# A change to a kernel

A Trainium2 kernel in raw Bass. Each change is traced through the code before it is run; then its result is given, and at the end why.

## The inputs

From the reference program:

~~~python
kernel_name = 'mk_early_fusion_d1_tok_img256_r4_9ddec7'
~~~

The reference program's inputs, by name, type and shape:

~~~text
x: float32 [8, 3, 64, 64]
txt: float32 [8, 77, 64]
L0_tok_ln1_g: float32 [192]
L0_tok_ln1_b: float32 [192]
L0_tok_W1: float32 [192, 64]
L0_tok_b1: float32 [64]
L0_tok_ln2_g: float32 [64]
L0_tok_ln2_b: float32 [64]
L0_tok_Wp1: float32 [64, 64]
L0_tok_bp1: float32 [64]
L0_tok_lnp_g: float32 [64]
L0_tok_lnp_b: float32 [64]
L0_tok_Wp2: float32 [64, 64]
L0_tok_bp2: float32 [64]
L0_attn_x_mix: float32 [6, 64]
L0_attn_W_r: float32 [64, 64]
L0_attn_W_k: float32 [64, 64]
L0_attn_W_v: float32 [64, 64]
L0_attn_W_o: float32 [64, 64]
L0_attn_A_w: float32 [64, 64]
L0_attn_B_w: float32 [64, 64]
L0_attn_b_w: float32 [64]
L0_attn_A_a: float32 [64, 64]
L0_attn_B_a: float32 [64, 64]
L0_attn_b_a: float32 [64]
L0_attn_A_g: float32 [64, 128]
L0_attn_B_g: float32 [128, 64]
L0_attn_k_k: float32 [64]
L0_attn_k_a: float32 [64]
L0_attn_r_k: float32 [64]
L0_attn_gn_w: float32 [64]
L0_attn_gn_b: float32 [64]
L0_ffn_Wg: float32 [64, 8]
L0_ffn_bg: float32 [8]
L0_ffn_bias: float32 [8]
L0_ffn_W1: float32 [8, 64, 128]
L0_ffn_b1: float32 [8, 128]
L0_ffn_W2: float32 [8, 128, 64]
L0_ffn_b2: float32 [8, 64]
~~~

## The kernel

This version passes the check below. Parts that the changes do not touch are left out, as marked.

~~~python
from contextlib import ExitStack
import numpy as np
import concourse.bass as bass
from concourse import mybir
F32 = mybir.dt.float32
F32R = mybir.dt.float32r
ALU = mybir.AluOpType
ACT = mybir.ActivationFunctionType
AX = mybir.AxisListType
P = 128
D = 64
BATCH = 8
G = 2
J = 4
C = 32
# ... lines 16 to 20 left out
NIMG = IMG // C
NTXT = -(-TXT // C)
NCH = 3 * NIMG + NTXT
NU = 1 + NIMG + NTXT
E = 8
EH = 128
T = 3
# ... lines 28 to 34 left out
def columns(*widths):
    at, out = 0, {}
    for name, width in widths:
        out[name] = slice(at, at + width)
        at += width
    return out, at
CONST, NCONST = columns(("ident", P), ("masks", 2 * P), ("suffix", P), ("m1", P),
# ... lines 42 to 45 left out
COLS, NCOLS = columns(("ln1_g", 2), ("ln1_b", 2), ("ln2_g", 1), ("ln2_b", 1), ("lnp_g", 1), ("lnp_b", 1),
                      ("mix", 6), ("b1e", E))
# ... lines 48 to 55 stand in the diff
    su = (same & (i[:, None] < i[None, :])).astype(np.float32)
    iu = (same & (i[:, None] <= i[None, :])).astype(np.float32)
# ... lines 58 to 72 left out
    t[:, CONST["fold"]] = np.tile(np.eye(D), (2, 1))
# ... lines 74 to 79 left out
def build(nc, patches, text, consts, pick, rows, cols, tokw, attw, w1, w2, out):
    ctx = ExitStack()
    with ctx:
        def sb(name, shape, dt=F32):
            return ctx.enter_context(nc.sbuf_tensor(name, shape, dt))
        def sem(name):
            return ctx.enter_context(nc.semaphore(name))
# ... lines 87 to 93 left out
        def const(name):
            return KC[:, CONST[name]]
# ... lines 96 to 100 left out
        def pairs(ap):
            return ap.rearrange("p (g d) -> p g d", g=2)
# ... lines 103 to 124 left out
        def two(name, shape, dt=F32):
            return [sb(f"{name}{s}", shape, dt) for s in range(2)]
# ... lines 127 to 137 left out
        KN = two("KN", [P, G, D])
        RR = two("RR", [P, G, D])
        T1 = two("T1", [P, G, D])
        K2 = two("K2", [P, G, D])
        B2 = two("B2", [P, G, D])
        MM = SQ
        BON = two("BON", [P, G, 1])
# ... lines 145 to 155 stand in the diff
        VB = two("VB", [P, G, J, D])
        QT = two("QT", [P, G, P])
# ... lines 158 to 171 stand in the diff
        CF = sb("CF", [P, GROUPS * Q, E])
        st2 = sb("st2", [P, Q, 6])
# ... lines 174 to 198 left out
        PS = ctx.enter_context(nc.psum_tensor("PS", [P, 8, 512], F32))
        def sems(names):
            return [sem(n) for n in names.split()]
        l_patch, l_text, l_ident, l_const, l_pick, l_rows, l_cols, l_tokw, l_attw, l_w1, l_w2 = sems(
            "l_patch l_text l_ident l_const l_pick l_rows l_cols l_tokw l_attw l_w1 l_w2")
        var_ready, rs_ready, xh_ready, tr_ready, nt_ready, mm_ready, zh_ready, zt_ready = sems(
            "var_ready rs_ready xh_ready tr_ready nt_ready mm_ready zh_ready zt_ready")
        dve0, pool0 = sems("dve0 pool0")
        memsets, xtr_ready, xt_dve, xt_act, w_rounded, w_rest, pick_ready, mix_ready, aab_ready, xhd_ready = sems(
            "memsets xtr_ready xt_dve xt_act w_rounded w_rest pick_ready mix_ready aab_ready xhd_ready")
        (proj_ready, hid_ready, rk_ready, th_ready, sgt_ready, sg_ready, za_ready, ta_ready, wg_ready,
         tw_ready, w_ready, cum_ready, ex_ready, ss_ready, rn_ready, hat_ready, kp_ready, ft_ready, ftc_ready,
         l_ready, p1t_ready, p1_ready) = sems(
# ... lines 212 to 225 stand in the diff
             "mv2_ready rs2_ready og_ready ogt_ready ogtc_ready att_ready mv3_ready rs3_ready xn_ready "
             "x1_ready rank_ready xr_ready xd_ready x2t_ready xhl_ready lg_ready ls_ready pex_ready "
             "cf_ready cr_ready cp_ready ct_ready ctc_ready")
        z_ready, c_ready, relu_done, hc_done, y_done, y_sum, ys_ready, fin_ready, fin_done, stored = sems(
            "z_ready c_ready relu_done hc_done y_done y_sum ys_ready fin_ready fin_done stored")
        dve2, pool2 = sems("dve2 pool2")
        block = ctx.enter_context(nc.Block())
        class Chain:
# ... lines 234 to 241 left out
            def link(self, ins):
                self.wait(self.mark(ins))
        SLOT = [0, 1, 2, 1, 2, 1] + list(range(NU - NTXT, NU))
        HQ = [2 * (k % NIMG) for k in range(3 * NIMG)] + [2 * NIMG + 2 * t for t in range(NTXT)]
        def skip(*_):
            pass
        def level(r, li, levels):
            return r * levels + li + 1
        SLOTS = ((NU - 2, NU - 1), (0, 1), (2, 3))
        def bank(s, i):
            return PS[:, 3 * s + i, :]
# ... lines 253 to 265 stand in the diff
            factors()
# ... lines 267 to 310 left out
            tlt(0, 3, 1)
            tlt(0, 3, 0)
            out(0, 0)
# ... lines 314 to 319 stand in the diff
            keep(1, 0)
            gates(1, 0)
            keep(1, 1)
# ... lines 323 to 344 left out
            lt(1, 3, 0)
            lt(1, 3, 1)
            tlt(1, 3, 0)
# ... lines 348 to 374 stand in the diff
            lt(2, 2, 0)
            lt(2, 2, 1)
            tlt(2, 2, 0)
            tlt(2, 2, 1)
            lt(2, 3, 0)
            tlt(2, 3, 0)
# ... lines 381 to 417 stand in the diff
            centre(2)
# ... lines 419 to 474 left out
        def _(sp):
# ... lines 476 to 479 left out
            sp.dma_start(W1raw, w1).then_inc(l_w1, 16)
# ... lines 481 to 488 left out
        def _(pool):
            c0 = Chain(pool, pool0)
# ... lines 491 to 501 left out
            def rsqrt0(i, tiles):
# ... lines 503 to 505 left out
                nc.gpsimd.tensor_tensor(rs0[:, t, :], rs0[:, t, :], half[:, 0:len(tiles)].unsqueeze(2), ALU.pow)\
                    .then_inc(rs_ready, 1)
            def patch():
# ... lines 509 to 523 stand in the diff
            c1 = Chain(pool, pool1)
            def block(dst, src):
                return nc.gpsimd.tensor_tensor(dst, src.to_broadcast([P, J, D]),
                                               const("block").rearrange("p (j d) -> p j d", j=J), ALU.mult)
# ... lines 528 to 531 left out
            def lora(r, s):
# ... lines 533 to 538 left out
                nc.gpsimd.tensor_tensor(RR[s][:, :, :], RK[s][:, :, 0, :], row("r_k"), ALU.mult)\
                    .then_inc(rr_ready, 1)
            def cum(r, s):
# ... lines 542 to 545 left out
                last.then_inc(vb_ready, 1)
            def gates(r, s):
                pool.wait_ge(k2_ready, 2 * r + (s + 1))
                pool.wait_ge(ex_ready, 2 * r + (s + 1))
# ... lines 550 to 572 stand in the diff
                    .then_inc(done, 1)
            def stats(i):
                pool.wait_ge(mv2_ready, i + 1)
                rsqrt(mv2, ve2, rs2, GN_EPS, rs2_ready)
            def att(i):
# ... lines 578 to 584 stand in the diff
            act.dma_start(HT[:, 4:10, :], text).then_inc(l_text, 16)
# ... lines 586 to 588 left out
            act.dma_start(pickraw, pick).then_inc(l_pick, 16)
            def texts():
                act.wait_ge(xtr_ready, 1)
                src = PS[:, 0:2, :].rearrange("p b n -> p (b n)").rearrange("p (q j c) -> p q j c", j=J, c=C)
# ... lines 593 to 597 left out
            def factors():
                act.wait_ge(l_pick, 16)
                copy(PK[:, :], pickraw).then_inc(pick_ready, 1)
                act.wait_ge(l_w1, 16)
                copy(W1h[:, :], W1raw).then_inc(w_rounded, 1)
            def image(i):
# ... lines 604 to 606 left out
                if i == 5:
                    act.wait_ge(tr_ready, 4)
                    act.wait_ge(memsets, 1)
                    src = PS[:, 7, :].rearrange("p (q j c) -> p q j c", j=J, c=C)
                    for u, q in ((0, 0), (1, 2), (2, 0)):
                        copy(XT[D:P, u, :, :, 1:C], src[D:P, q:q + 2, :, 0:C - 1])
# ... lines 613 to 623 stand in the diff
                act.wait_ge(proj_ready, 2 * r + (s + 1))
                copy(RK[s][:, :, :, :].rearrange("p g w d -> p (g w d)"), bank(s, 0)).then_inc(rk_ready, 1)
# ... lines 626 to 636 left out
            def cum(r, s):
                act.wait_ge(cum_ready, 2 * r + (s + 1))
                if r:
# ... lines 640 to 668 stand in the diff
            def split(i):
                act.wait_ge(xn_ready, i + 1)
                copy(XD[:, :, 0, :], XN[:, :, :]).then_inc(xr_ready, 1)
            def feat(i, h):
# ... lines 673 to 676 left out
            def rank(i):
                act.wait_ge(ls_ready, i + 1)
                nc.scalar.activation(PX[:, :, :], LS[:, :, :], ACT.Exp).then_inc(pex_ready, 1)
            def parts(i):
                act.wait_ge(cf_ready, i + 1)
                copy(CP[:, :, 0, :].bitcast(F32R), CF[:, i * Q:(i + 1) * Q, :]).then_inc(cr_ready, 1)
            def weights(i, h):
# ... lines 684 to 694 left out
            def total(u):
                act.wait_ge(y_sum, u + 1)
                if u:
# ... lines 698 to 704 stand in the diff
            V = nc.vector
            TT, TS, STT = V.tensor_tensor, V.tensor_scalar, V.scalar_tensor_tensor
            c0 = Chain(dve, dve0)
# ... lines 708 to 749 left out
            def factors():
# ... lines 751 to 757 left out
                src = PS[:, 0:2, :].rearrange("p b n -> p (b n)").rearrange("p (q j c) -> p q j c", j=J, c=C)
# ... lines 759 to 769 left out
            def image(i):
# ... lines 771 to 779 left out
                if i == 1:
                    TS(nT0[:, :, :], features, col("ln2_g"), col("ln2_b"), ALU.mult, ALU.add).then_inc(nt_ready, 1)
                if i == 3:
                    TS(nT0[:, :, :], features, lnpH[:, 0:1], lnpH[:, 1:2], ALU.mult, ALU.add).then_inc(zh_ready, 1)
                    dve.wait_ge(zh_ready, 1)
                    dve.wait_ge(zt_ready, 1)
                    STT(nT0[:, :, :], th0[:, :, :], 1.0, nT0[:, :, :], ALU.add, ALU.mult).then_inc(nt_ready, 1)
# ... lines 787 to 790 left out
                if i == 5:
                    side_by_side(IMAGE, n0, 5).then_inc(xh_ready, 1)
                    dve.wait_ge(tr_ready, 4)
                    src = PS[:, 7, :].rearrange("p (q j c) -> p q j c", j=J, c=C)
# ... lines 795 to 801 left out
            def proj(r, s):
                dve.wait_ge(rk_ready, 2 * r + (s + 1))
                TT(ZA[s][:, :, :], RK[s][:, :, 3, :], row("b_a"), ALU.add).then_inc(za_ready, 1)
# ... lines 805 to 807 left out
                V.tensor_reduce(SS[s][:, :, :], SQ[s][:, :, :], AX.X, ALU.add).then_inc(ss_ready, 1)
            def lora(r, s):
                dve.wait_ge(tw_ready, 2 * r + (s + 1))
                TS(LW[s][:, :, :], TWd[s][:, :, :], DECAY / 2, DECAY / 2, ALU.mult, ALU.add).then_inc(w_ready, 1)
            def cum(r, s):
# ... lines 813 to 817 left out
                STT(K2[s][:, :, :], T1[s][:, :, :], 1.0, RK[s][:, :, 1, :], ALU.add, ALU.mult)\
                    .then_inc(k2_ready, 1)
# ... lines 820 to 822 left out
                dve.wait_ge(k2_ready, 2 * r + (s + 1))
                dve.wait_ge(rr_ready, 2 * r + (s + 1))
                mm = c1.mark(TT(MM[s][:, :, :], RR[s][:, :, :], K2[s][:, :, :], ALU.mult))
                c1.wait(kn[s])
                b2[s] = c1.mark(STT(B2[s][:, :, :], TA[s][:, :, :], 1.0, KN[s][:, :, :], ALU.add, ALU.mult))
                c1.wait(mm)
                bon[s] = c1.mark(V.tensor_reduce(BON[s][:, :, :], MM[s][:, :, :], AX.X, ALU.add))
            def hats(r, s):
                if r == 1:
# ... lines 832 to 845 stand in the diff
                dve.wait_ge(wg_ready, 2 * r + (s + 1))
# ... lines 847 to 854 left out
                TT(kept[:, :, ARC["GB"]].rearrange("p u (g d) -> p (u g) d", g=G), gate, VBN[s][:, :, :],
                   ALU.mult).then_inc(gb_ready, 1)
            def products(r, s):
                dve.wait_ge(l_const, 16)
                dve.wait_ge(l_ident, 16)
                masks = const("masks")
                for g in range(G):
                    dve.wait_ge(l_ready, 4 * r + (2 * s + g + 1))
                    last = TT(AT[s][:, g, :], bank(s, 2 - g)[:, 0:P], masks[:, 0:P], ALU.mult)
                c1.link(last)
                c1.link(TT(QA[s][:, :, :], AT[s][:, :, :], twice(const("m1")), ALU.mult))
# ... lines 866 to 877 stand in the diff
                    .then_inc(ysb_ready[s], 1)
            def tlt(r, li, s):
                if li < 3:
                    dve.wait_ge(pp_ready[s], level(r, li, 3))
                    TT(flat(PI[s][:, :, :]), flat(PI[s][:, :, :]), bank(s, 2)[:, 0:G * P], ALU.add)\
                        .then_inc(pu_ready[s], 1)
                dve.wait_ge(qq_ready[s], level(r, li, 4))
# ... lines 885 to 901 stand in the diff
                    last = V.bn_stats(st[:, q, :], src(q))
                m.link(last)
                for q in range(Q):
                    last = V.bn_aggr(mv[:, q, :], st[:, q, :])
                last.then_inc(done, 1)
# ... lines 907 to 913 stand in the diff
                for q in range(Q):
                    last = STT(X1[:, q, :], OO[:, i * Q + q, :], mv2[:, q, 0:1], arch(i, q, "GW"),
                               ALU.subtract, ALU.mult)
                last.then_inc(x1_ready, 1)
            def heads(i):
# ... lines 919 to 923 left out
            def att(i):
# ... lines 925 to 931 left out
            def split(i):
# ... lines 933 to 936 left out
                TT(XN[:, :, :], XN[:, :, :], rs3[:, :, :].to_broadcast([P, Q, D]), ALU.mult).then_inc(xn_ready, 1)
            def rest(i):
                dve.wait_ge(xn_ready, i + 1)
                dve.wait_ge(xr_ready, i + 1)
                TT(XD[:, :, 1, :], XN[:, :, :], XD[:, :, 0, :].bitcast(F32), ALU.subtract).then_inc(xd_ready, 1)
            def per_tile(ap):
                return ap.to_broadcast([P, Q, E])
            def rank(i):
# ... lines 945 to 951 left out
                TT(LS[:, :, :], LG[:, :, :], per_tile(M1[:, :, :]), ALU.subtract).then_inc(ls_ready, 1)
# ... lines 953 to 958 left out
                V.tensor_reduce(RKs[:, :, :].unsqueeze(3), D2[:, :, :, :], AX.X, ALU.add).then_inc(rank_ready, 1)
            def choose(i):
# ... lines 961 to 965 left out
                TT(CF[:, i * Q:(i + 1) * Q, :], PM[:, :, :], per_tile(RC[:, :, :]), ALU.mult).then_inc(cf_ready, 1)
            def parts(i):
# ... lines 968 to 980 left out
            def fold(u):
                dve.wait_ge(fin_ready, u + 1)
                h = H1[:, u * HALF:(u + 1) * HALF, :]
# ... lines 984 to 990 stand in the diff
        def _(pe):
            mm = nc.tensor.matmul
            def transpose(dst, src):
# ... lines 994 to 1037 left out
            masks = const("masks")
            def tile(t, g):
                return t[:, g * P:(g + 1) * P]
            def proj(r, s):
# ... lines 1042 to 1047 left out
                if r:
                    pe.wait_ge(p1_ready, 2 * (r - 1) + (s + 1))
                    pe.wait_ge(gb_ready, 2 * (r - 1) + (s + 1))
# ... lines 1051 to 1066 left out
            def cum(r, s):
# ... lines 1068 to 1072 left out
                for g in range(G):
                    last = mm(bank(s, 0)[g * D:(g + 1) * D, 3 * P:3 * P + J], LW[s][:, g, :], const("seq"),
                              start=True, stop=True)
# ... lines 1076 to 1106 stand in the diff
                    mm(bank(s, 1)[:, P + g * D:P + (g + 1) * D], LKT[s][:, g, 1, :], RK[s][:, g, 2, :],
                       start=True, stop=True)
                    last = mm(bank(s, 1)[g * D:(g + 1) * D, 2 * P:4 * P], KP[s][:, g, :],
                              VB[s][:, g, :, :].rearrange("p j d -> p (j d)"), start=True, stop=True)
                last.then_inc(lvov_ready, 1)
# ... lines 1112 to 1118 stand in the diff
                    last = mm(bank(s, 2)[:, g * P:(g + 1) * P], AT[s][:, g, :], PI[s][:, g, :],
                              start=True, stop=True)
                last.then_inc(y_ready[s], 1)
            def tlt(r, li, s):
                pe.wait_ge(q_ready[s], level(r, li, 5))
                pe.wait_ge(ysb_ready[s], level(r, li, 4))
                if li == 0:
                    pe.wait_ge(lv_ready, 2 * r + (s + 1))
# ... lines 1127 to 1134 left out
                last.then_inc(qq_ready[s], 1)
            def out(r, s):
# ... lines 1137 to 1188 stand in the diff
                                     OG[:, G * c:G * (c + 1), :].rearrange("p g d -> p (g d)"))
                last.then_inc(ogt_ready, 1)
            def att(i):
# ... lines 1192 to 1196 left out
            def feat(i, h):
# ... lines 1198 to 1206 left out
            def rank(i):
# ... lines 1208 to 1212 left out
            def weights(i, h):
# ... lines 1214 to 1226 left out
            def experts(u, v):
                if u == 0 and v == 0:
                    pe.wait_ge(w_rounded, 1)
                    pe.wait_ge(w_rest, 1)
                    pe.wait_ge(pick_ready, 1)
# ... lines 1232 to 1237 left out
                for e in (2 * v, 2 * v + 1):
# ... lines 1239 to 1243 left out
                    mm(z, W1l[:, e * EH:(e + 1) * EH], xhl, start=False, stop=True).then_inc(z_ready, 1)
# ... lines 1245 to 1262 left out
            def fold(u):
# ... lines 1264 to 1266 left out
                for t in range(HALF):
                    last = mm(PS[:, FIN_BANK, t * D:(t + 1) * D], YS[:, t * P:(t + 1) * P], const("fold"),
# ... lines 1269 to 1275 stand in the diff
    import concourse.bacc as _bacc
    from concourse import mybir as _mybir
# ... lines 1278 to 1327 left out
~~~

## The check

Each version is built for the chip and then run in the instruction-level simulator with its race detector on. The run must end, and the outputs must be finite and agree with the reference within bounds. A version can fail by a data race, a semaphore race, a deadlock, NaN or inf, wrong values, a read of memory that it has not written, or a refusal by the build. The simulator fills memory that was never written with NaN and refuses most reads of bytes that still belong to an earlier tile.

## Change 1, to the kernel above

~~~diff
--- before.py
+++ after.py
@@ -48,8 +48,8 @@
 TOKW, NTOKW = columns(("W1", 2 * D), ("Wp1", P), ("Wp2", P))
 ATTW, NATTW = columns(("rkv", 3 * D), ("A_w", D), ("A_g", P), ("A_aT", P), ("B_a", D), ("B_w", D), ("B_g", D),
                       ("W_o", 2 * D), ("Wg", E), ("b2", P))
-ARC, NARC = columns(("U", P), ("Wf", G * P), ("OV", P), ("H", 2 * P), ("GW", P), ("GB", P), ("Bp", G * J * D),
-                    ("LrbT", 2 * P), ("Rf", G * P), ("E", J))
+ARC, NARC = columns(("OV", P), ("H", J * D), ("GW", P), ("GB", P), ("T", J * P), ("Rf", G * P))
+BLK = J * D
 def constants():
     i = np.arange(P)
     same = (i[:, None] // C) == (i[None, :] // C)
@@ -145,11 +145,11 @@
         VBN = T1
         EX = two("EX", [P, 3, G, D])
         NN = two("NN", [P, G, D])
-        HA = [two(f"HA{i}_", [P, G, D]) for i in range(2)]
+        LVHA = [two(f"LVHA{i}_", [P, 2, G, D]) for i in range(2)]
         HAT = two("HAT", [P, 3, G, D])
-        BP = two("BP", [P, G, D])
+        BP = [two(f"BP{i}_", [P, G, D]) for i in range(2)]
         KP = two("KP", [P, G, D])
-        FA = two("FA", [P, 2, P])
+        FA = [two(f"FA{i}_", [P, 2, P]) for i in range(2)]
         FZ = two("FZ", [P, G, 2, P])
         AT = two("AT", [P, G, P])
         LKT = two("LKT", [P, G, 2, P])
@@ -158,14 +158,16 @@
         PI = two("PI", [P, G, P])
         YI = two("YI", [P, G, P])
         QA = YI
-        LV = two("LV", [P, G, D])
+        EJ = [two(f"EJ{i}_", [P, J]) for i in range(2)]
+        BL = two("BL", [P, G, BLK + P])
+        UW = [t[:, :, :].rearrange("p g (w d) -> p g w d", w=2) for t in PI]
+        UB = [t[:, :, :, :].rearrange("p g w t -> p g (w t)").rearrange("p g (j d) -> p g j d", j=J) for t in LKT]
+        DE = [t[:, :, :].rearrange("p g t -> p (g t)").rearrange("p (j d) -> p j d", j=J) for t in YI]
+        HO = two("HO", [P, BLK + P])
         ARCH = sb("ARCH", [P, NU, NARC])
-        W1raw = ARCH[:, 0, ARC["OV"].start:ARC["OV"].start + E * EH]
-        pickraw = ARCH[0:2 * E, 1, ARC["OV"].start:ARC["OV"].start + E * P]
+        W1raw = ARCH[:, 0, 0:E * EH]
+        pickraw = ARCH[0:2 * E, 1, 0:E * P]
         ST = two("ST", [P, J * D])
-        ES = sb("ES", [P, J * D])
-        EHs = sb("EHs", [P, J * D])
-        SA = sb("SA", [P, G, D])
         OO = sb("OO", [P, NCH * G, D])
         H1 = sb("H1", [P, NCH * G, D])
         XHL = [sb(f"XHL{i}", [P, Q, P], F32R) for i in range(GROUPS)]
@@ -212,14 +214,15 @@
              "proj_ready hid_ready rk_ready th_ready sgt_ready sg_ready za_ready ta_ready wg_ready "
              "tw_ready w_ready cum_ready ex_ready ss_ready rn_ready hat_ready kp_ready ft_ready ftc_ready "
              "l_ready p1t_ready p1_ready")
-        (lvov_ready, lv_ready, uw_ready, vb_ready,
-         arch_act, arch_dve, arch_pool, bp_ready, rr_ready, k2_ready, rf_ready, gb_ready, dve1, pool1) = sems(
-             "lvov_ready lv_ready uw_ready vb_ready "
-             "arch_act arch_dve arch_pool bp_ready rr_ready k2_ready rf_ready gb_ready dve1 pool1")
+        (lvov_ready, lv_ready, uw_ready, uwc_ready, vb_ready, ub_ready, de_ready, fold_ready, hov_ready, hoc_ready,
+         t_ready,
+         lrb_ready, bpb_ready, bp_ready, rr_ready, k2_ready, gb_ready, blocks, dve1, pool1) = sems(
+             "lvov_ready lv_ready uw_ready uwc_ready vb_ready ub_ready de_ready fold_ready hov_ready hoc_ready "
+             "t_ready "
+             "lrb_ready bpb_ready bp_ready rr_ready k2_ready gb_ready blocks dve1 pool1")
         y_ready, ysb_ready, pp_ready, pu_ready, qq_ready, q_ready = (
             sems(f"{n}0 {n}1") for n in ("y_ready", "ysb_ready", "pp_ready", "pu_ready", "qq_ready", "q_ready"))
-        s_ready, sap_ready, sa_ready, ops_ready, sps_ready, eh_ready, es_ready, oo_ready = sems(
-            "s_ready sap_ready sa_ready ops_ready sps_ready eh_ready es_ready oo_ready")
+        s_ready, ops_ready, sps_ready, oo_ready = sems("s_ready ops_ready sps_ready oo_ready")
         (mv2_ready, rs2_ready, og_ready, ogt_ready, ogtc_ready, att_ready, mv3_ready, rs3_ready, xn_ready,
          x1_ready, rank_ready, xr_ready, xd_ready, x2t_ready, xhl_ready, lg_ready, ls_ready, pex_ready,
          cf_ready, cr_ready, cp_ready, ct_ready, ctc_ready) = sems(
@@ -253,13 +256,17 @@
         def wide(r, s):
             return PS[:, 6 + s, :] if r else bank(s, 1)
         DONE = {u: 2 * r + s + 1 for r, us in enumerate(SLOTS) for s, u in enumerate(us)}
+        LAST = NU - 1
+        STEPS = NCH - 1
+        def without(u, r, s):
+            return 2 * r + s + 1 - (2 * r + s + 1 >= DONE[u])
         IMAGE, TEXT = range(4), range(4, 10)
         SCAN_BANK, Z_BANK, C_BANK, Y_BANK, FIN_BANK = (6, 7), (3, 4), (5, 0), 1, 2
         OUT_BANK = (2, 1, 7)
         FFN_BANK = (2, 6, 7)
         def run(patch=skip, texts=skip, factors=skip, image=skip, proj=skip, lora=skip, cum=skip, hats=skip,
-                gates=skip, products=skip, keep=skip, turn=skip, apply=skip, lt=skip, tlt=skip, out=skip,
-                scan_a=skip, scan_b=skip, stats=skip, centre=skip, heads=skip, att=skip, split=skip, rest=skip,
+                gates=skip, products=skip, keep=skip, turn=skip, apply=skip, lt=skip, tlt=skip, out=skip, fuse=skip,
+                step=skip, read=skip, stats=skip, centre=skip, heads=skip, att=skip, split=skip, rest=skip,
                 feat=skip, rank=skip, choose=skip, parts=skip, weights=skip, experts=skip, total=skip, fold=skip):
             patch()
             texts()
@@ -314,6 +321,8 @@
             hats(1, 0)
             out(0, 1)
             hats(1, 1)
+            fuse(0, 0)
+            fuse(0, 1)
             products(1, 0)
             products(1, 1)
             turn(1, 0)
@@ -348,27 +357,27 @@
             tlt(1, 3, 1)
             out(1, 0)
             hats(2, 0)
+            out(1, 1)
             hats(2, 1)
+            fuse(1, 0)
             gates(2, 0)
+            fuse(1, 1)
             gates(2, 1)
-            out(1, 1)
             products(2, 0)
             products(2, 1)
             turn(2, 0)
             turn(2, 1)
             keep(2, 0)
-            scan_a(0)
             keep(2, 1)
             apply(2, 0)
             lt(2, 0, 0)
             apply(2, 1)
-            scan_b(0)
             lt(2, 0, 1)
             tlt(2, 0, 0)
-            scan_a(1)
+            step(1)
             tlt(2, 0, 1)
             lt(2, 1, 0)
-            scan_b(1)
+            read(1)
             lt(2, 1, 1)
             tlt(2, 1, 0)
             tlt(2, 1, 1)
@@ -381,37 +390,38 @@
             lt(2, 3, 1)
             out(2, 0)
             tlt(2, 3, 1)
-            scan_a(2)
             out(2, 1)
-            scan_b(2)
-            scan_a(3)
-            scan_b(3)
-            scan_a(4)
+            fuse(2, 0)
+            step(2)
+            read(2)
             stats(0)
+            step(3)
             centre(0)
-            scan_b(4)
+            fuse(2, 1)
+            read(3)
+            step(4)
             heads(0)
-            scan_a(5)
+            read(4)
+            step(5)
             att(0)
-            scan_b(5)
-            scan_a(6)
+            read(5)
+            step(6)
+            stats(1)
             split(0)
-            stats(1)
+            read(6)
+            centre(1)
             rest(0)
-            scan_b(6)
+            step(7)
             feat(0, 0)
-            centre(1)
-            scan_a(7)
+            read(7)
             feat(0, 1)
             heads(1)
             rank(0)
-            scan_b(7)
+            read(8)
             choose(0)
             att(1)
-            scan_a(8)
             split(1)
             parts(0)
-            scan_b(8)
             weights(0, 0)
             stats(2)
             rest(1)
@@ -509,15 +519,20 @@
                 rsqrt0(0, IMAGE)
             def texts():
                 rsqrt0(1, TEXT)
-                for name in ("Wf", "Rf"):
-                    w = ARC[name]
-                    c0.link(nc.gpsimd.memset(ARCH[0:D, :, w.start + P:w.stop], 0.0))
-                    c0.link(nc.gpsimd.memset(ARCH[D:P, :, w.start:w.start + P], 0.0))
-                nc.gpsimd.memset(ST[0][:, :], 0.0).then_inc(memsets, 1)
-                pool.wait_ge(memsets, 2)
             def factors():
                 pool.wait_ge(w_rounded, 1)
                 nc.gpsimd.tensor_tensor(W1l[:, :], W1raw, W1h[:, :].bitcast(F32), ALU.subtract).then_inc(w_rest, 1)
+                pool.wait_ge(w_rest, 1)
+                pool.wait_ge(pick_ready, 1)
+                w = ARC["Rf"]
+                t = ARCH[:, :, ARC["T"]].rearrange("p u (j g d) -> p u j g d", j=J, g=G)
+                for u in range(1, LAST):
+                    nc.gpsimd.memset(t[0:D, u, :, 1, :], 0.0)
+                c0.link(nc.gpsimd.memset(ARCH[0:D, :, w.start + P:w.stop], 0.0))
+                for u in range(1, LAST):
+                    nc.gpsimd.memset(t[D:P, u, :, 0, :], 0.0)
+                nc.gpsimd.memset(ARCH[D:P, :, w.start:w.start + P], 0.0).then_inc(blocks, 1)
+                pool.wait_ge(blocks, 1)
             def image(i):
                 if i % 2 == 0:
                     rsqrt0(2 + i // 2, IMAGE)
@@ -550,23 +565,38 @@
                 nc.gpsimd.tensor_tensor(KP[s][:, :, :], K2[s][:, :, :], EX[s][:, 2, :, :], ALU.mult)\
                     .then_inc(kp_ready, 1)
                 pool.wait_ge(bp_ready, 2 * r + (s + 1))
-                for g in range(G):
-                    w = ARC["Bp"].start + g * J * D
-                    last = block(ARCH[:, SLOTS[r][s], w:w + J * D].rearrange("p (j d) -> p j d", j=J),
-                                 BP[s][:, g:g + 1, :])
-                last.then_inc(arch_pool, 1)
+                if r:
+                    pool.wait_ge(fold_ready, 2 * (r - 1) + (s + 1))
+                for g in range(G):
+                    last = block(BL[s][:, g, 0:BLK].rearrange("p (j d) -> p j d", j=J),
+                                 BP[r % 2][s][:, g:g + 1, :])
+                last.then_inc(bpb_ready, 1)
+            def fuse(r, s):
+                u = SLOTS[r][s]
+                if u not in (0, LAST):
+                    pool.wait_ge(qq_ready[s], level(r, 3, 4))
+                    nc.gpsimd.tensor_tensor(DE[s], const("fold").unsqueeze(1).to_broadcast([P, J, D]),
+                                            EJ[r % 2][s][:, :].unsqueeze(2).to_broadcast([P, J, D]), ALU.mult)\
+                        .then_inc(de_ready, 1)
+                pool.wait_ge(uwc_ready, 2 * r + (s + 1))
+                if u != LAST:
+                    for g in range(G):
+                        last = block(UB[s][:, g, :, :], UW[s][:, g, 0:1, :])
+                    last.then_inc(ub_ready, 1)
+                pool.wait_ge(hoc_ready, 2 * r + (s + 1))
+                pool.wait_ge(lv_ready, 2 * r + (s + 1))
+                arch = ARCH[:, u, :]
+                ov = arch[:, ARC["OV"]]
+                if u == 0:
+                    nc.gpsimd.tensor_tensor(arch[:, ARC["H"]], arch[:, ARC["H"]], HO[s][:, P:], ALU.add)
+                    nc.gpsimd.tensor_tensor(OO[:, 0:G, :].rearrange("p g d -> p (g d)"), ov, HO[s][:, 0:P], ALU.add)\
+                        .then_inc(hov_ready, 1)
+                elif u == LAST:
+                    nc.gpsimd.tensor_tensor(ov, ov, HO[s][:, 0:P], ALU.add).then_inc(hov_ready, 1)
+                else:
+                    both = arch[:, ARC["OV"].start:ARC["H"].stop]
+                    nc.gpsimd.tensor_tensor(both, both, HO[s][:, :], ALU.add).then_inc(hov_ready, 1)
             c2 = Chain(pool, pool2)
-            def scan_a(k):
-                if k:
-                    pool.wait_ge(s_ready, k)
-                u = SLOT[k]
-                pool.wait_ge(arch_act, DONE[u])
-                nc.gpsimd.tensor_tensor(ES[:, :].rearrange("p (j d) -> p j d", j=J),
-                                        ST[k % 2][:, :].rearrange("p (j d) -> p j d", j=J),
-                                        ARCH[:, u, ARC["E"]].unsqueeze(2).to_broadcast([P, J, D]), ALU.mult)\
-                    .then_inc(es_ready, 1)
-                pool.wait_ge(es_ready, k + 1)
-                nc.gpsimd.tensor_tensor(EHs[:, :], ES[:, :], ARCH[:, u, ARC["H"]], ALU.add).then_inc(eh_ready, 1)
             def rsqrt(mv, ve, rs, eps, done):
                 c2.link(nc.gpsimd.tensor_scalar(ve[:, :, :], mv[:, :, 1:2], eps, None, ALU.add))
                 nc.gpsimd.tensor_tensor(rs[:, :, :], ve[:, :, :], half[:, 0:Q].unsqueeze(2), ALU.pow)\
@@ -578,7 +608,7 @@
                 pool.wait_ge(mv3_ready, i + 1)
                 rsqrt(mv3, ve3, rs3, EPS, rs3_ready)
             run(patch=patch, texts=texts, factors=factors, image=image, proj=proj, lora=lora, cum=cum, gates=gates,
-                scan_a=scan_a, stats=stats, att=att)
+                fuse=fuse, stats=stats, att=att)
         @block.scalar
         def _(act):
             copy = nc.scalar.copy
@@ -613,11 +643,6 @@
                     for u, q in ((1, 0), (2, 2), (3, 2)):
                         last = copy(XT[D:P, u, :, :, 0:1], src[D:P, q:q + 2, :, C - 1:C])
                     last.then_inc(xt_act, 1)
-            def by_tile(n, name, src):
-                for g in range(G):
-                    w, rows_g = ARC[name].start + g * P, slice(g * D, (g + 1) * D)
-                    last = copy(ARCH[rows_g, n, w:w + P], src[rows_g])
-                return last
             def proj(r, s):
                 if r == 1:
                     act.wait_ge(w_rest, 1)
@@ -640,29 +665,33 @@
                     act.wait_ge(kp_ready, 2 * (r - 1) + (s + 1))
                 nc.scalar.activation(EX[s][:, :, :, :].rearrange("p w g d -> p (w g d)"),
                                      bank(s, 0)[:, 0:3 * P], ACT.Exp)
-                nc.scalar.activation(ARCH[:, SLOTS[r][s], ARC["E"]], bank(s, 0)[:, 3 * P:3 * P + J], ACT.Exp)
+                nc.scalar.activation(EJ[r % 2][s][:, :], bank(s, 0)[:, 3 * P:3 * P + J], ACT.Exp)
                 nc.scalar.activation(NN[s][:, :, :].rearrange("p g d -> p (g d)"), bank(s, 0)[:, 0:P],
                                      ACT.Exp, scale=-1.0).then_inc(ex_ready, 1)
             def hats(r, s):
                 act.wait_ge(ft_ready, 2 * r + (s + 1))
-                copy(FA[s][:, :, :].rearrange("p w t -> p (w t)"), bank(s, 0)[:, 0:2 * P])
+                copy(FA[r % 2][s][:, :, :].rearrange("p w t -> p (w t)"), bank(s, 0)[:, 0:2 * P])
                 for g in range(G):
                     rows_g = slice(g * D, (g + 1) * D)
                     last = copy(FZ[s][rows_g, g, :, :].rearrange("p w t -> p (w t)"),
                                 bank(s, 0)[rows_g, 2 * P:4 * P])
                 last.then_inc(ftc_ready, 1)
-                by_tile(SLOTS[r][s], "Rf", bank(s, 0)[:, P:2 * P]).then_inc(rf_ready, 1)
             def turn(r, s):
                 act.wait_ge(p1t_ready, 2 * r + (s + 1))
                 copy(PI[s][:, :, :].rearrange("p g t -> p (g t)"), bank(s, 0)[:, 0:G * P]).then_inc(p1_ready, 1)
             def apply(r, s):
                 act.wait_ge(lvov_ready, 2 * r + (s + 1))
                 copy(ARCH[:, SLOTS[r][s], ARC["OV"].start:ARC["H"].stop], bank(s, 1)[:, P:4 * P])
-                copy(LV[s][:, :, :].rearrange("p g d -> p (g d)"), bank(s, 1)[:, 0:P]).then_inc(lv_ready, 1)
+                copy(LVHA[r % 2][s][:, 0, :, :], pairs(bank(s, 1)[:, 0:P])).then_inc(lv_ready, 1)
             def out(r, s):
                 act.wait_ge(uw_ready, 2 * r + (s + 1))
-                copy(ARCH[:, SLOTS[r][s], ARC["U"]], bank(s, 2)[:, 0:P])
-                by_tile(SLOTS[r][s], "Wf", bank(s, 2)[:, P:2 * P]).then_inc(arch_act, 1)
+                copy(UW[s].rearrange("p g w d -> p (g w d)"), bank(s, 2)[:, 0:2 * P]).then_inc(uwc_ready, 1)
+            def fuse(r, s):
+                act.wait_ge(fold_ready, 2 * r + (s + 1))
+                if r:
+                    act.wait_ge(hov_ready, 2 * (r - 1) + (s + 1))
+                kept = P if SLOTS[r][s] == LAST else P + BLK
+                copy(HO[s][:, 0:kept], bank(s, 2)[:, 0:kept]).then_inc(hoc_ready, 1)
             def heads(i):
                 act.wait_ge(ogt_ready, i + 1)
                 copy(OGT[:, :, :].rearrange("p c t -> p (c t)"), PS[:, OUT_BANK[i], 0:T * P]).then_inc(ogtc_ready, 1)
@@ -698,7 +727,7 @@
                     act.wait_ge(fin_ready, u)
                 copy(YS[:, :], PS[:, Y_BANK, 0:HALF * P]).then_inc(ys_ready, 1)
             run(texts=texts, factors=factors, image=image, proj=proj, lora=lora, cum=cum, hats=hats, turn=turn,
-                apply=apply, out=out, heads=heads, split=split, feat=feat, rank=rank, parts=parts, weights=weights,
+                apply=apply, out=out, fuse=fuse, heads=heads, split=split, feat=feat, rank=rank, parts=parts, weights=weights,
                 experts=experts, total=total)
         @block.vector
         def _(dve):
@@ -832,14 +861,12 @@
                     dve.wait_ge(w_rest, 1)
                 dve.wait_ge(ex_ready, 2 * r + (s + 1))
                 c1.wait(b2[s])
-                if r:
-                    dve.wait_ge(arch_pool, 2 * (r - 1) + (s + 1))
                 EXs = EX[s]
-                STT(HA[r % 2][s][:, :, :], KN[s][:, :, :], -1.0, EXs[:, 1, :, :], ALU.mult, ALU.mult)
+                STT(LVHA[r % 2][s][:, 1, :, :], KN[s][:, :, :], -1.0, EXs[:, 1, :, :], ALU.mult, ALU.mult)
                 TT(HAT[s][:, 0, :, :], RK[s][:, :, 0, :], EXs[:, 0, :, :], ALU.mult)
                 STT(HAT[s][:, 1, :, :], B2[s][:, :, :], 0.5, NN[s][:, :, :], ALU.mult, ALU.mult)
                 TT(HAT[s][:, 2, :, :], K2[s][:, :, :], NN[s][:, :, :], ALU.mult).then_inc(hat_ready, 1)
-                STT(BP[s][:, :, :], B2[s][:, :, :], 0.5, EXs[:, 2, :, :], ALU.mult, ALU.mult)\
+                STT(BP[r % 2][s][:, :, :], B2[s][:, :, :], 0.5, EXs[:, 2, :, :], ALU.mult, ALU.mult)\
                     .then_inc(bp_ready, 1)
             def gates(r, s):
                 kept = ARCH[:, SLOTS[r][s]:SLOTS[r][s] + 1, :]
@@ -866,12 +893,13 @@
                 TT(QT[s][:, :, :], QA[s][:, :, :], twice(ident), ALU.add).then_inc(q_ready[s], 1)
             def keep(r, s):
                 masks = const("masks")
+                if r:
+                    dve.wait_ge(fold_ready, 2 * (r - 1) + (s + 1))
                 for g in range(G):
                     L = bank(s, 2 - g)
                     TT(LKT[s][:, g, :, :].rearrange("p w t -> p (w t)"), L[:, 2 * P:4 * P], masks, ALU.mult)
-                    lrb = ARC["LrbT"].start + g * P
-                    last = TT(ARCH[:, SLOTS[r][s], lrb:lrb + P], L[:, P:2 * P], masks[:, P:2 * P], ALU.mult)
-                last.then_inc(arch_dve, 1)
+                    last = TT(BL[s][:, g, BLK:], L[:, P:2 * P], masks[:, P:2 * P], ALU.mult)
+                last.then_inc(lrb_ready, 1)
             def lt(r, li, s):
                 dve.wait_ge(y_ready[s], level(r, li, 4))
                 TT(YI[s][:, :, :], pairs(bank(s, 2)[:, 0:G * P]), twice(const(f"m{LEVELS[li]}")), ALU.mult)\
@@ -885,17 +913,35 @@
                 TT(flat(QT[s][:, :, :]), flat(QT[s][:, :, :]), bank(s, 1)[:, 0:G * P], ALU.add)\
                     .then_inc(q_ready[s], 1)
             m = Chain(dve, dve2)
-            def scan_a(k):
-                dve.wait_ge(arch_act, DONE[SLOT[k]])
-                dve.wait_ge(sap_ready, k + 1)
-                TT(SA[:, :, :], pairs(PS[:, SCAN_BANK[k % 2], 0:P]), pairs(ARCH[:, SLOT[k], ARC["U"]]), ALU.add)\
-                    .then_inc(sa_ready, 1)
-            def scan_b(k):
-                dve.wait_ge(eh_ready, k + 1)
-                dve.wait_ge(sps_ready, k + 1)
-                TT(ST[1 - k % 2][:, :], EHs[:, :], PS[:, SCAN_BANK[1 - k % 2], 0:J * D], ALU.add).then_inc(s_ready, 1)
-                dve.wait_ge(ops_ready, k + 1)
-                TT(OO[:, G * k:G * (k + 1), :], pairs(PS[:, SCAN_BANK[k % 2], P:2 * P]),
+            def fuse(r, s):
+                u = SLOTS[r][s]
+                if u == 0:
+                    return
+                dve.wait_ge(blocks, 1)
+                dve.wait_ge(fold_ready, 2 * r + (s + 1))
+                for g in range(G):
+                    rows_g = slice(g * D, (g + 1) * D)
+                    last = TT(ARCH[rows_g, u, ARC["Rf"]][:, g * P:(g + 1) * P], bank(s, 1)[rows_g, BLK:BLK + P],
+                              FA[r % 2][s][rows_g, 1, :], ALU.add)
+                if u != LAST:
+                    dve.wait_ge(de_ready, len([v for v in DONE if v not in (0, LAST) and DONE[v] <= DONE[u]]))
+                    t = ARCH[:, u, ARC["T"]].rearrange("p (j g d) -> p j g d", j=J, g=G)
+                    for g in range(G):
+                        rows_g = slice(g * D, (g + 1) * D)
+                        last = TT(t[rows_g, :, g, :], bank(s, 1)[rows_g, 0:BLK].rearrange("p (j d) -> p j d", j=J),
+                                  DE[s][rows_g, :, :], ALU.add)
+                last.then_inc(t_ready, 1)
+            def state(k):
+                return ARCH[:, 0, ARC["H"]] if k == 1 else ST[k % 2][:, :]
+            def step(k):
+                u = SLOT[k]
+                dve.wait_ge(hov_ready, DONE[u])
+                dve.wait_ge(sps_ready, k)
+                TT(state(k + 1), ARCH[:, u, ARC["H"]], PS[:, SCAN_BANK[0], 0:BLK], ALU.add).then_inc(s_ready, 1)
+            def read(k):
+                dve.wait_ge(hov_ready, DONE[SLOT[k]])
+                dve.wait_ge(ops_ready, k)
+                TT(OO[:, G * k:G * (k + 1), :], pairs(PS[:, SCAN_BANK[1], 0:P]),
                    pairs(ARCH[:, SLOT[k], ARC["OV"]]), ALU.add).then_inc(oo_ready, 1)
             def variances_of(src, st, mv, done):
                 for q in range(Q):
@@ -907,7 +953,8 @@
             def arch(i, q, name):
                 return pairs(ARCH[:, SLOT[i * T + q // G], ARC[name]])[:, q % G, :]
             def stats(i):
-                dve.wait_ge(oo_ready, (i + 1) * T)
+                dve.wait_ge(hov_ready, DONE[0])
+                dve.wait_ge(oo_ready, (i + 1) * T - 1)
                 variances_of(lambda q: OO[:, i * Q + q, :], st2, mv2, mv2_ready)
             def centre(i):
                 dve.wait_ge(mv2_ready, i + 1)
@@ -984,7 +1031,7 @@
                 TT(h, h, PS[:, FIN_BANK, 0:HALF * D].rearrange("p (q d) -> p q d", q=HALF), ALU.add)\
                     .then_inc(fin_done, 1)
             run(patch=patch, texts=texts, factors=factors, image=image, proj=proj, lora=lora, cum=cum, hats=hats,
-                gates=gates, products=products, keep=keep, lt=lt, tlt=tlt, scan_a=scan_a, scan_b=scan_b,
+                gates=gates, products=products, keep=keep, lt=lt, tlt=tlt, fuse=fuse, step=step, read=read,
                 stats=stats, centre=centre, heads=heads, att=att, split=split, rest=rest, rank=rank, choose=choose,
                 parts=parts, experts=experts, fold=fold)
         @block.tensor
@@ -1076,31 +1123,32 @@
                 last.then_inc(cum_ready, 1)
             def hats(r, s):
                 pe.wait_ge(hat_ready, 2 * r + (s + 1))
-                for w, hat in enumerate((HA[r % 2][s], *(HAT[s][:, w, :, :] for w in range(3)))):
+                for w, hat in enumerate((LVHA[r % 2][s][:, 1, :, :], *(HAT[s][:, w, :, :] for w in range(3)))):
                     last = transpose(bank(s, 0)[:, w * P:(w + 1) * P], hat.rearrange("p g d -> p (g d)"))
                 last.then_inc(ft_ready, 1)
             def products(r, s):
                 pe.wait_ge(ftc_ready, 2 * r + (s + 1))
                 if r:
                     pe.wait_ge(q_ready[s], level(r - 1, 4, 5))
-                    pe.wait_ge(arch_act, 2 * (r - 1) + (s + 1))
+                    pe.wait_ge(t_ready, without(0, r - 1, s))
+                    pe.wait_ge(hoc_ready, 2 * (r - 1) + (s + 1))
                 for g in range(G):
                     if g and r == 0:
                         pe.wait_ge(gb_ready, 2 * r + (s + 1))
-                    ar = FA[s][:, :, :].rearrange("p w t -> p (w t)")
+                    ar = FA[r % 2][s][:, :, :].rearrange("p w t -> p (w t)")
                     mm(bank(s, 2 - g)[:, 0:2 * P], FZ[s][:, g, 0, :], ar, start=True, stop=True)
                     mm(bank(s, 2 - g)[:, 2 * P:4 * P], FZ[s][:, g, 1, :], ar, start=True, stop=True)\
                         .then_inc(l_ready, 1)
             def turn(r, s):
                 pe.wait_ge(q_ready[s], level(r, 0, 5))
-                pe.wait_ge(rf_ready, 2 * r + (s + 1))
+                pe.wait_ge(ftc_ready, 2 * r + (s + 1))
                 for g in range(G):
                     last = transpose(bank(s, 0)[:, g * P:(g + 1) * P], QT[s][:, g, :])
                 last.then_inc(p1t_ready, 1)
             def apply(r, s):
                 pe.wait_ge(vb_ready, 2 * r + (s + 1))
                 pe.wait_ge(kp_ready, 2 * r + (s + 1))
-                pe.wait_ge(arch_dve, 2 * r + (s + 1))
+                pe.wait_ge(lrb_ready, 2 * r + (s + 1))
                 for g in range(G):
                     mm(bank(s, 1)[:, g * D:(g + 1) * D], LKT[s][:, g, 0, :], RK[s][:, g, 2, :],
                        start=True, stop=True)
@@ -1112,7 +1160,7 @@
             def lt(r, li, s):
                 if li == 0:
                     pe.wait_ge(p1_ready, 2 * r + (s + 1))
-                    pe.wait_ge(arch_dve, 2 * r + (s + 1))
+                    pe.wait_ge(lrb_ready, 2 * r + (s + 1))
                 else:
                     pe.wait_ge(pu_ready[s], level(r, li - 1, 3))
                 for g in range(G):
@@ -1137,52 +1185,59 @@
                 pe.wait_ge(lv_ready, 2 * r + (s + 1))
                 pe.wait_ge(q_ready[s], level(r, 4, 5))
                 for g in range(G):
-                    mm(bank(s, 2)[:, g * D:(g + 1) * D], QT[s][:, g, :], LV[s][:, g, :], start=True, stop=True)
-                    last = mm(bank(s, 2)[g * D:(g + 1) * D, P:2 * P], HA[r % 2][s][:, g, :], QT[s][:, g, :],
+                    last = mm(bank(s, 2)[:, g * P:(g + 1) * P], QT[s][:, g, :],
+                              LVHA[r % 2][s][:, :, g, :], start=True, stop=True)
+                last.then_inc(uw_ready, 1)
+            def fuse(r, s):
+                u = SLOTS[r][s]
+                pe.wait_ge(uwc_ready, 2 * r + (s + 1))
+                pe.wait_ge(bpb_ready, 2 * r + (s + 1))
+                first = BLK if u == LAST else 0
+                if u:
+                    for g in range(G):
+                        mm(bank(s, 1)[g * D:(g + 1) * D, first:BLK + P], UW[s][:, g, 1, :], BL[s][:, g, first:],
+                           start=True, stop=True)
+                if u != LAST:
+                    pe.wait_ge(ub_ready, without(LAST, r, s))
+                    for g in range(G):
+                        mm(bank(s, 2)[g * D:(g + 1) * D, P:P + BLK], BP[r % 2][s][:, g, :],
+                           UB[s][:, g, :, :].rearrange("p j d -> p (j d)"), start=True, stop=True)
+                for g in range(G):
+                    last = mm(bank(s, 2)[:, g * D:(g + 1) * D], BL[s][:, g, BLK:], UW[s][:, g, 0, :],
                               start=True, stop=True)
-                last.then_inc(uw_ready, 1)
-            def scan_a(k):
-                done = DONE[SLOT[k]]
-                pe.wait_ge(arch_act, done)
-                pe.wait_ge(arch_dve, done)
-                pe.wait_ge(arch_pool, done)
-                if k == 0:
-                    pe.wait_ge(memsets, 2)
+                last.then_inc(fold_ready, 1)
+            def state(k):
+                return ARCH[:, 0, ARC["H"]] if k == 1 else ST[k % 2][:, :]
+            def step(k):
+                u = SLOT[k]
+                pe.wait_ge(t_ready, DONE[u] - (DONE[u] >= DONE[0]))
+                if k == 1:
+                    pe.wait_ge(hov_ready, DONE[0])
                     pe.wait_ge(gb_ready, NU)
-                if k:
-                    pe.wait_ge(s_ready, k)
-                if k >= 2:
+                else:
+                    pe.wait_ge(s_ready, k - 1)
+                t = ARCH[:, u, ARC["T"]]
+                for j in range(J):
+                    last = mm(PS[:, SCAN_BANK[0], j * D:(j + 1) * D], t[:, j * P:(j + 1) * P],
+                              state(k)[:, j * D:(j + 1) * D], start=True, stop=True)
+                last.then_inc(sps_ready, 1)
+            def read(k):
+                if k > 1:
                     pe.wait_ge(oo_ready, k - 1)
-                wf = ARCH[:, SLOT[k], ARC["Wf"]]
+                    pe.wait_ge(s_ready, k - 1)
+                if k == NCH - 1:
+                    pe.wait_ge(t_ready, NU - 1)
+                rf = ARCH[:, SLOT[k], ARC["Rf"]]
                 for g in range(G):
                     for j in range(J):
-                        last = mm(PS[j * C:(j + 1) * C, SCAN_BANK[k % 2], g * D:(g + 1) * D],
-                                  wf[:, g * P + j * C:g * P + (j + 1) * C], ST[k % 2][:, j * D:(j + 1) * D],
+                        last = mm(PS[j * C:(j + 1) * C, SCAN_BANK[1], g * D:(g + 1) * D],
+                                  rf[:, g * P + j * C:g * P + (j + 1) * C], state(k)[:, j * D:(j + 1) * D],
                                   start=True, stop=True)
-                last.then_inc(sap_ready, 1)
-            def scan_b(k):
-                u = SLOT[k]
-                pe.wait_ge(sa_ready, k + 1)
-                if k:
-                    pe.wait_ge(oo_ready, k)
-                for j in range(J):
-                    for g in range(G):
-                        bp = ARC["Bp"].start + (g * J + j) * D
-                        last = mm(PS[g * D:(g + 1) * D, SCAN_BANK[1 - k % 2], j * D:(j + 1) * D],
-                                  ARCH[:, u, bp:bp + D], SA[:, g, :], start=True, stop=True)
-                last.then_inc(sps_ready, 1)
-                for g in range(G):
-                    o = slice(P + g * D, P + (g + 1) * D)
-                    for j in range(J):
-                        mm(PS[j * C:(j + 1) * C, SCAN_BANK[k % 2], o],
-                           ARCH[:, u, ARC["Rf"]][:, g * P + j * C:g * P + (j + 1) * C],
-                           ST[k % 2][:, j * D:(j + 1) * D], start=True, stop=False)
-                    last = mm(PS[:, SCAN_BANK[k % 2], o], ARCH[:, u, ARC["LrbT"]][:, g * P:(g + 1) * P], SA[:, g, :],
-                              start=False, stop=True)
                 last.then_inc(ops_ready, 1)
             def heads(i):
                 if i == 0:
-                    pe.wait_ge(arch_act, NU)
+                    pe.wait_ge(hoc_ready, NU)
+                    pe.wait_ge(t_ready, NU - 1)
                 pe.wait_ge(og_ready, i + 1)
                 for c in range(T):
                     last = transpose(PS[:, OUT_BANK[i], c * P:(c + 1) * P],
@@ -1269,7 +1324,7 @@
                               start=True, stop=True)
                 last.then_inc(fin_ready, 1)
             run(patch=patch, texts=texts, image=image, proj=proj, lora=lora, cum=cum, hats=hats, products=products,
-                turn=turn, apply=apply, lt=lt, tlt=tlt, out=out, scan_a=scan_a, scan_b=scan_b, heads=heads, att=att,
+                turn=turn, apply=apply, lt=lt, tlt=tlt, out=out, fuse=fuse, step=step, read=read, heads=heads, att=att,
                 feat=feat, rank=rank, weights=weights, experts=experts, total=total, fold=fold)
 def kernel(**inputs):
     import numpy as _np
~~~

### Trace

1. Hunks in diff order.
 - ARC is relaid: OV 0–127, H 128–383, GW 384–511, GB 512–639, T 640–1151, Rf 1152–1407.
 - LVHA, BP and FA are doubled by round parity. EJ, BL and HO are new. UW aliases PI, UB aliases LKT, DE aliases YI. ES, EHs, SA and LV go, and W1raw and pickraw move to column 0.
 - The semaphore lists change: arch_*, rf, sap, sa, eh and es go; ten names arrive.
 - `without`, LAST and the run order change; fuse, step and read replace scan_a and scan_b.
 - Pool: zero fills move to factors, `gates` writes BL, `fuse` is new.
 - ACT: cum, hats, apply and out are retargeted, `fuse` is new.
 - DVE: hats, keep, fuse, step, read and stats.
 - PE: hats, products, turn, apply, lt, out, fuse, step, read and heads.

2. Constants. SLOTS has six units, so NU=6. `SLOT` has six entries plus NTXT, and NU−NTXT=3, so SLOT=[0,1,2,1,2,1,3,4,5] and NCH=9. DONE is 4:1, 5:2, 0:3, 1:4, 2:5, 3:6, and LAST=5. The unpacked names of the large list are 10+1+9, matching the strings. Space: ARCH loses 644 words × 6 × 4 = 15456 B, while the additions stay near 11 KB net, so it shrinks.

3. Do the raw loads collide with the zero fills? W1raw is slot 0, columns 0–1023; pickraw is slot 1, partitions 0–15, columns 0–1023. Pool waits `w_rest` and `pick_ready` before the memsets of T in slots 1–4 and of Rf. ACT produces pick_ready in its own factors without needing Pool. DVE waits `blocks` before any T or Rf write. Fill and write cover complementary halves. Slot 0's columns 0–1023 are overwritten only in round 1, behind the w_rest waits of ACT proj and DVE hats.

4. Is the removed ST[0] memset missed? state(1) is `ARCH[:, 0, ARC["H"]]`; ST[0] is first written by step(1) as state(2). PE's `memsets, 2` wait goes; ACT's printed wait asks for 1. The remaining increment is in left-out lines.

5. UW over PI. ACT `out` copies after uw_ready, which PE raises after every lt read of PI. Readers are Pool's UB product and PE fuse. The next PI writer is ACT turn(r+1), behind PE's p1t_ready, issued after fuse; PE fuse waited ub_ready wherever Pool reads. Counts: ub rises for (0,0), (1,0), (1,1), (2,0), (2,1), and without(5) gives 1, 2, 3, 4, 5. These match.

6. UB over LKT. Pool writes after uwc_ready, long after PE apply read LKT. DVE keep(r+1) waits `fold_ready` 2r+s+1 before overwriting. The same wait covers BL columns 256–383, and Pool gates waits it for BL columns 0–255.

7. DE over YI. Pool waits qq_ready[s] ≥ 4r+4, so PE tlt(3) has read YI. DVE reads DE in fuse and overwrites YI as QA only in later products, behind l_ready, which PE raises in products(r+1,s) after its t_ready wait. de_ready counts: unit 4→1, 1→2, 2→3, 3→4; the list length in the wait gives the same.

8. Parity buffers. EJ[0] is rewritten by cum(2,s), which waits kp_ready of (1,s); Pool gates(1,s) comes after Pool fuse(0,·). FA[0], BP[0] and LVHA[0] are rewritten from DVE hats(2,·), after DVE fuse(0,·) waited fold_ready. FA's ACT write follows through hat_ready and ft_ready. The lost `arch_pool` wait guarded a single BP, now doubled.

9. PSUM in fuse. bank(s,1)[0:384] was last read by DVE tlt(3), and PE out waited q_ready 5r+5. bank(s,2)[0:384] is written after uwc_ready. The two column ranges of bank(s,2), 0–127 and 128–383, are single start/stop groups, so cleared bits harm nothing. DVE reads bank(s,1) and ACT bank(s,2) only after fold_ready. Products(r+1) waits t_ready and hoc_ready: t values for (0,0), (0,1), (1,0), (1,1) are 1, 2, 2, 3, and DVE raises 1, 2, none, 3. After round 2, heads(0) waits hoc 6 and t 5, before banks 2 and 1 are reused. The widest output is 384 fp32, inside a 2 KiB bank.

10. Recurrence. PE: t_ready wait for k=1 is 4−1=3, for k=2 4, for k=6 5, for k=7 1. k=1 also waits hov 3 and gb 6, freeing banks 6 and 7. Step k waits s_ready k−1, so DVE has emptied bank 6. DVE step(3) writes ST[0] while read(2) used it: PE issued read(2) before step(3), and sps_ready 3 is later in that FIFO. read(k) waits oo_ready k−1 for bank 7; read(8) waits s_ready 7 and t 5. FFN bank 6 is reused after that s_ready 7. OO gets 8 increments; stats waits 2, 5, 8 plus hov 3 for chunk 0.

11. Values. W^T·Bp per j plus diag(E_j) gives T; the `(j g d)` layout matches `t[:, j*P:(j+1)*P]`. Rf + W^T·LrbT, OV + Lrb·U and H + Bp^T·U are the algebraic expansion of the old two-stage scan. With a zero initial state, chunk 0 needs only OV and H; the last chunk needs no T. BL's masked columns and HO's 128/256 split agree with OV,H being adjacent.

12. Is there a cycle? Pool fuse(0,0) raises de and ub, then waits hoc. PE fuse needs bpb 1 (earlier Pool gates), uwc 1 and ub 1; ACT fuse follows. In round 1, Pool gates(2,0) stands before Pool fuse(1,1); it needs bp 5 and fold 3, both from work placed earlier. ACT fuse(1,0) needs hov 1. DVE stats(0) needs oo 2 from read(2), earlier. Each wait points backward in the run list.

13. Operands. Pool touches SBUF only. DVE fuse has one PSUM input and one SBUF input on the same rows. PE out uses the stepped `LVHA[...][:, :, g, :]`, 2×64 elements into 128 flat columns: element counts agree and partitions stay in dim 0. Whether the builder demands equal shapes is not settled by the lines, and the Trainium skill does not say.

14. Weighing: the riskiest new access is Pool's write of UB over LKT with its reuse, closed by `dve.wait_ge(fold_ready, 2 * (r - 1) + (s + 1))` in keep. The residual doubt is the 3-D matmul operand and the left-out memset lines. The forecast is a pass.

Verdict before the run: it passes the check (chance of passing: 80 in 100).

### Result

The version passed the check. It also gave the right result on a Trainium2 chip.

## Why change 1 passed

A near version failed with a data race:

~~~text
PsumBankConflict: PSUM bank conflict (core 0): PE WRITE(PS) and the earlier Activation READ(PS) both use PSUM bank 1, partitions 0-31, and nothing orders them: the earlier instruction is Activation instruction #40 and engine PE is only synchronized with Activation instructions through #38.
Prior Instruction I-376 : ACT TensorCopy out=[dt.float32@ARCH_set+5632:[[8448, 128], [1, 256]]] in=[dt.float32@PS_set+768:[[4096, 128], [1, 256]]]  update:S[ho_ready]++1
[cut]
~~~

From that version to this one (the hunks that bear on the fault; 5 others are left out):

~~~diff
--- before.py
+++ after.py
@@ -49,5 +49,5 @@
 ATTW, NATTW = columns(("rkv", 3 * D), ("A_w", D), ("A_g", P), ("A_aT", P), ("B_a", D), ("B_w", D), ("B_g", D),
                       ("W_o", 2 * D), ("Wg", E), ("b2", P))
-ARC, NARC = columns(("H", J * D), ("OV", P), ("GW", P), ("GB", P), ("T", J * P), ("Rf", G * P))
+ARC, NARC = columns(("OV", P), ("H", J * D), ("GW", P), ("GB", P), ("T", J * P), ("Rf", G * P))
 BLK = J * D
 def constants():
@@ -216,8 +216,8 @@
              "l_ready p1t_ready p1_ready")
         (lvov_ready, lv_ready, uw_ready, uwc_ready, vb_ready, ub_ready, de_ready, fold_ready, hov_ready, hoc_ready,
-         ho_ready, t_ready,
+         t_ready,
          lrb_ready, bpb_ready, bp_ready, rr_ready, k2_ready, gb_ready, blocks, dve1, pool1) = sems(
              "lvov_ready lv_ready uw_ready uwc_ready vb_ready ub_ready de_ready fold_ready hov_ready hoc_ready "
-             "ho_ready t_ready "
+             "t_ready "
              "lrb_ready bpb_ready bp_ready rr_ready k2_ready gb_ready blocks dve1 pool1")
         y_ready, ysb_ready, pp_ready, pu_ready, qq_ready, q_ready = (
@@ -585,15 +585,15 @@
                     last.then_inc(ub_ready, 1)
                 pool.wait_ge(hoc_ready, 2 * r + (s + 1))
-                pool.wait_ge(ho_ready, 2 * r + (s + 1))
+                pool.wait_ge(lv_ready, 2 * r + (s + 1))
                 arch = ARCH[:, u, :]
                 ov = arch[:, ARC["OV"]]
                 if u == 0:
-                    nc.gpsimd.tensor_tensor(arch[:, ARC["H"]], arch[:, ARC["H"]], HO[s][:, 0:BLK], ALU.add)
-                    nc.gpsimd.tensor_tensor(OO[:, 0:G, :].rearrange("p g d -> p (g d)"), ov, HO[s][:, BLK:], ALU.add)\
+                    nc.gpsimd.tensor_tensor(arch[:, ARC["H"]], arch[:, ARC["H"]], HO[s][:, P:], ALU.add)
+                    nc.gpsimd.tensor_tensor(OO[:, 0:G, :].rearrange("p g d -> p (g d)"), ov, HO[s][:, 0:P], ALU.add)\
                         .then_inc(hov_ready, 1)
                 elif u == LAST:
-                    nc.gpsimd.tensor_tensor(ov, ov, HO[s][:, BLK:], ALU.add).then_inc(hov_ready, 1)
+                    nc.gpsimd.tensor_tensor(ov, ov, HO[s][:, 0:P], ALU.add).then_inc(hov_ready, 1)
                 else:
-                    both = arch[:, ARC["H"].start:ARC["OV"].stop]
+                    both = arch[:, ARC["OV"].start:ARC["H"].stop]
                     nc.gpsimd.tensor_tensor(both, both, HO[s][:, :], ALU.add).then_inc(hov_ready, 1)
             c2 = Chain(pool, pool2)
@@ -682,7 +682,6 @@
             def apply(r, s):
                 act.wait_ge(lvov_ready, 2 * r + (s + 1))
+                copy(ARCH[:, SLOTS[r][s], ARC["OV"].start:ARC["H"].stop], bank(s, 1)[:, P:4 * P])
                 copy(LVHA[r % 2][s][:, 0, :, :], pairs(bank(s, 1)[:, 0:P])).then_inc(lv_ready, 1)
-                copy(ARCH[:, SLOTS[r][s], ARC["OV"]], bank(s, 1)[:, P:2 * P])
-                copy(ARCH[:, SLOTS[r][s], ARC["H"]], bank(s, 1)[:, 2 * P:4 * P]).then_inc(ho_ready, 1)
             def out(r, s):
                 act.wait_ge(uw_ready, 2 * r + (s + 1))
~~~

The tightest place is ACT `apply`. It reads bank(s,1) columns 128–511 into ARCH and columns 0–127 into LVHA. The only printed semaphore that returns this bank to PE is `lv_ready`, which PE takes in `tlt` with `if li == 0: pe.wait_ge(lv_ready, 2 * r + (s + 1))`. Here the wide copy comes first and `.then_inc(lv_ready, 1)` sits on the last copy. The skill pages give ScalarE a strict FIFO and fire an engine-attached increment on completion, so the wait covers both reads.

The near version put `lv_ready` on the first of three copies and `ho_ready` on the last. Only Pool waited for `ho_ready`. The message fits: the input at `PS_set+768` is bank 1 column 256, the H copy, carrying `S[ho_ready]++1`. PE is ordered through ACT #38, likely the LV copy, while the H copy is #40. The PE instruction is not named; it is likely a `tlt` product, whose result DVE reads from bank(s,1) after `qq_ready`. Putting OV before H in ARC matches the PSUM order, so one copy can serve both. Pool's wait on `lv_ready` then covers ARCH as well.

The deciding rule is in the PSUM page and the message: two engines may not touch one bank and quadrant unordered, even at other columns.

The trace in hindsight. The forecast was right. The closest is step 9, which settled who last read bank(s,1) before `fuse` but never tested the earlier handover from ACT `apply` to PE `tlt`. No step looked at which copy in `apply` carries `lv_ready`, the point on which the near version failed, so the pass was reached without closing that risk. Step 14 named UB over LKT as the riskiest access instead. Step 13 left open the stepped `LVHA[...][:, :, g, :]` operand; the build, the simulator and the chip run settle that it is accepted. Step 4 rested partly on left-out lines for `memsets`; the run ended, so that wait was met.

To carry over. When a change reorders or splits several reads of one PSUM bank on one engine, check that the semaphore which the next writer waits for covers the last of those reads, even where the reads and the write use different columns.
